# A change to a kernel

A Trainium2 kernel in Tile for eight cores. Each change is traced through the code before it is run; then its result is given, and at the end why.

## The inputs

From the reference program:

~~~python
kernel_name = 'mk_seq_preln_d1_jaxref_r4_01d07f'
~~~

The reference program's inputs, by name, type and shape, before any split over the cores:

~~~text
L0_attn_x: bfloat16 [16, 512, 256]
L0_attn_W_in: bfloat16 [768, 256]
L0_attn_W_out: bfloat16 [256, 384]
L0_attn_A_log: bfloat16 [384, 8]
L0_attn_B: bfloat16 [384, 8]
L0_attn_C: bfloat16 [384, 8]
L0_attn_ln_in_g: bfloat16 [256]
L0_attn_ln_in_b: bfloat16 [256]
L0_attn_ln_out_g: bfloat16 [256]
L0_attn_ln_out_b: bfloat16 [256]
L0_ffn_w1: bfloat16 [8, 1024, 256]
L0_ffn_w2: bfloat16 [8, 256, 512]
L0_ffn_router_w: bfloat16 [8, 256]
~~~

## The kernel

This version passes the check below.

~~~python
from concourse import mybir
import concourse.bass as bass
from concourse.dve_ops import TENSOR_MUL_SAT
from concourse.libnrt import PhysicalAddress
from concourse.replica_groups import get_dma_mask_from_physical, logical_to_physical_core_id
F32 = mybir.dt.float32
BF = mybir.dt.bfloat16
FH = mybir.dt.float16
U16 = mybir.dt.uint16
I32 = mybir.dt.int32
OP = mybir.AluOpType
AF = mybir.ActivationFunctionType
AX = mybir.AxisListType
D = 256
DI = 384
NG = 24
YS = 64.0
EPS = 1e-5
LN001 = -4.605170185988091
LN09 = -0.10536051565782628
TANH5 = 0.9999092042625951
def input_shard_spec():
    return {"L0_attn_x": (("core_a", "core_b", "hbm"), None, None)}
def kernel(tc, ins, outs):
    nc = tc.nc
    v, s, g, t = nc.vector, nc.scalar, nc.gpsimd, nc.tensor
    out = outs[0]
    x_d = ins["L0_attn_x"][:, :, :].flatten_outer_dims()
    with (
        tc.sbuf_pool(name="cst", bufs=1) as cp,
        tc.sbuf_pool(name="wrk", bufs=2) as wp,
        tc.psum_pool(name="ps", bufs=1) as pp,
    ):
        fctx = tc.sbuf_pool(name="front", bufs=1)
        fp = fctx.__enter__()
        keep = ("big", "every", "x2", "xb", "z2", "pos", "pw", "cnt0", "cnt1", "cnt2", "cnt3", "ixs0", "ixs1", "ixs2", "ixs3", "idb", "idh", "fin", "woutT", "gof",
                "rwT", "jr", "jm", "neghalf", "tri", "ones", "sel16", "e256", "rmp")
        def ct(shape, dt, name):
            return (cp if name in keep else fp).tile(shape, dt, name=name, tag=name)
        x = ct([128, 8, D], BF, "x")
        xv = x_d.rearrange("(c j) d -> c j d", j=8)
        nc.sync.dma_start(x[:, 0:4, :], xv[:, 0:4, :])
        nc.sync.dma_start(x[:, 4:8, :], xv[:, 4:8, :])
        winT = ct([128, 2, 768], BF, "winT")
        nc.sync.dma_start_transpose(winT[:], ins["L0_attn_W_in"][:, :])
        woutT = ct([128, 3, D], BF, "woutT")
        nc.sync.dma_start_transpose(woutT[:], ins["L0_attn_W_out"][:, :])
        big = ct([128, 5, 8192], FH, "big")
        w1v = [big[:, q, :].bitcast(BF).rearrange("p (e k f) -> p e k f", e=4, k=2) for q in (0, 2)]
        w2T = big[:, 4, :].bitcast(BF).rearrange("p (e m d) -> p e m d", e=8, m=4)
        for e in range(8):
            nc.sync.dma_start_transpose(w1v[e // 4][:, e % 4, :, :], ins["L0_ffn_w1"][e])
            nc.sync.dma_start_transpose(w2T[:, e, :, :], ins["L0_ffn_w2"][e])
        every = ct([128, 4, 8, 512], BF, "every")
        evf = every[:].rearrange("p q r f -> p (q r f)")
        g.memset(evf[:, 12288:16384], 0.0)
        g.memset(evf[:, 4608:6144], 0.0)
        def yv(q, a, n):
            return big[:, q, a : a + n]
        par = ct([16, 3, NG, 8], BF, "par")
        for i, n in enumerate(("L0_attn_A_log", "L0_attn_B", "L0_attn_C")):
            s.dma_start(par[:, i, :, :], ins[n][:, :].rearrange("(g p) d -> p g d", p=16))
        gb = ct([128, 2, 2], BF, "gb")
        for i, n in enumerate(("L0_attn_ln_in_g", "L0_attn_ln_in_b")):
            s.dma_start(gb[:, i, :], ins[n][:].rearrange("(k p) -> p k", p=128))
        rw = ct([8, D], BF, "rw")
        s.dma_start(rw[:], ins["L0_ffn_router_w"][:, :])
        gob = ct([128, 2, D], BF, "gob")
        for i, n in enumerate(("L0_attn_ln_out_g", "L0_attn_ln_out_b")):
            s.dma_start(gob[:, i, :], ins[n][:].unsqueeze(0).to_broadcast([128, D]))
        ramp = ct([128, 128], F32, "ramp")
        g.iota(ramp[:], [[1, 128]], base=0, channel_multiplier=-1, allow_small_or_imprecise_dtypes=True)
        idh = ct([128, 128], FH, "idh")
        v.tensor_scalar(idh[:], ramp[:], 0.0, None, OP.is_equal)
        idb = ct([128, 128], BF, "idb")
        v.tensor_scalar(idb[:], ramp[:], 0.0, None, OP.is_equal)
        r3 = ramp[:].rearrange("q (a b) -> q a b", b=16)
        eq = ct([128, 8, 16], F32, "eq")
        v.tensor_scalar(eq[:], r3, 0.0, None, OP.is_equal)
        dlt = ct([128, 16], F32, "dlt")
        v.tensor_reduce(dlt[:], eq[:].rearrange("q a b -> q b a"), AX.X, OP.add)
        jm = ct([128, 8], F32, "jm")
        v.tensor_reduce(jm[:], eq[:], AX.X, OP.add)
        jr = ct([128, 8], F32, "jr")
        g.iota(jr[:], [[1, 8]], base=0, channel_multiplier=0, allow_small_or_imprecise_dtypes=True)
        jj = ct([128, 8], F32, "jj")
        jcol = ct([128, 1], F32, "jcol")
        v.tensor_tensor(jj[:], jm[:], jr[:], OP.mult)
        v.tensor_reduce(jcol[:], jj[:], AX.X, OP.add)
        sg = ct([128, 8], F32, "sg")
        v.memset(sg[:], 1.0)
        v.memset(sg[:, 1::2], -1.0)
        sgp = ct([128, 1], F32, "sgp")
        v.tensor_tensor(jj[:], jm[:], sg[:], OP.mult)
        v.tensor_reduce(sgp[:], jj[:], AX.X, OP.add)
        m7 = ct([128, 1], F32, "m7")
        v.tensor_scalar(m7[:], jcol[:], -1.0, 7.0, OP.mult, OP.add)
        dj = ct([128, 8], F32, "dj")
        v.tensor_scalar(dj[:], jr[:], jcol[:], None, OP.subtract)
        msg = ct([128, 8], F32, "msg")
        v.tensor_scalar(msg[:], dj[:], 0.0, sgp[:], OP.is_ge, OP.mult)
        v.tensor_tensor(msg[:], msg[:], sg[:], OP.mult)
        v.tensor_scalar(dj[:], dj[:], 0.0, None, OP.max)
        jp1 = ct([128, 8], F32, "jp1")
        v.tensor_scalar(jp1[:], jr[:], 1.0, None, OP.add)
        tri = ct([128, 128], BF, "tri")
        v.tensor_scalar(tri[:], ramp[:], 0.0, None, OP.is_gt)
        ones = ct([128, 128], BF, "ones")
        v.memset(ones[:], 1.0)
        sel16 = ct([128, 128], F32, "sel16")
        v.tensor_copy(sel16[:].rearrange("c (a b) -> c a b", b=16), dlt[:].unsqueeze(1).to_broadcast([128, 8, 16]))
        e256 = ct([128, 8], F32, "e256")
        v.tensor_scalar(e256[:], jr[:], 256.0, -1.0, OP.mult, OP.add)
        rmp = ct([128, 256], FH, "rmp")
        g.iota(rmp[:], [[1, 256]], base=0, channel_multiplier=0, allow_small_or_imprecise_dtypes=True)
        sel = ct([16, 128], BF, "sel")
        v.tensor_copy(sel[:].rearrange("p (j q) -> p j q", q=16), idb[0:16, 0:16].unsqueeze(1).to_broadcast([16, 8, 16]))
        pA = pp.tile([128, 512], F32, name="pA", tag="g0")
        pB = pp.tile([128, 512], F32, name="pB", tag="g1")
        pf = par[:].rearrange("p i g d -> p (i g d)")
        t.matmul(pA[:, 0:384], sel[:], pf[:, 0:384], start=True, stop=True)
        t.matmul(pB[:, 0:192], sel[:], pf[:, 384:576], start=True, stop=True)
        lnd = ct([128, NG, 8], F32, "lnd")
        v.tensor_scalar(lnd[:].rearrange("q g d -> q (g d)"), pA[:, 0:192], LN001, 0.0, OP.max, OP.min)
        v.tensor_scalar(lnd[:], lnd[:], LN09, None, OP.add)
        bw = ct([128, NG, 8], F32, "bw")
        wv = ct([128, NG, 8], F32, "wv")
        s.activation(bw[:].rearrange("q g d -> q (g d)"), pA[:, 192:384], AF.Copy, scale=0.1 * YS)
        v.tensor_tensor(wv[:].rearrange("q g d -> q (g d)"), bw[:].rearrange("q g d -> q (g d)"), pB[:, 0:192], OP.mult)
        def dmul(eng, dst, vals, msk):
            eng.tensor_tensor(
                dst.rearrange("q g (a p) -> q (g a) p", p=16),
                vals[:].rearrange("q g a -> q (g a)").unsqueeze(2).to_broadcast([128, NG * 8, 16]),
                msk[:].unsqueeze(1).to_broadcast([128, NG * 8, 16]),
                OP.mult,
            )
        dltL = ct([128, 16], F32, "dltL")
        v.tensor_scalar(dltL[:], dlt[:], sgp[:], -1.0, OP.mult, OP.mult)
        eL = ct([128, NG, 8], F32, "eL")
        s.activation(eL[:], lnd[:], AF.Exp, scale=m7[:])
        Lm = yv(1, 0, 3072).rearrange("p (g c) -> p g c", g=NG)
        dmul(g, Lm, eL, dltL)
        tmp = ct([128, NG, 8], F32, "tmp")
        lnds = ct([128, NG], F32, "lnds")
        wds = ct([128, NG], F32, "wds")
        jmb = jm[:].unsqueeze(1).to_broadcast([128, NG, 8])
        v.tensor_tensor(tmp[:], lnd[:], jmb, OP.mult)
        v.tensor_reduce(lnds[:], tmp[:], AX.X, OP.add)
        v.tensor_tensor(tmp[:], wv[:], jmb, OP.mult)
        v.tensor_reduce(wds[:], tmp[:], AX.X, OP.add)
        e3 = ct([128, NG, 8], F32, "e3")
        v.tensor_tensor(e3[:], lnds[:].unsqueeze(2).to_broadcast([128, NG, 8]), jp1[:].unsqueeze(1).to_broadcast([128, NG, 8]), OP.mult)
        s.activation(e3[:], e3[:], AF.Exp)
        d8 = ct([128, NG], F32, "d8")
        v.tensor_copy(d8[:], e3[:, :, 7])
        D8 = evf[:, 0:3072].bitcast(FH).rearrange("p (g c) -> p g c", g=NG)
        s.activation(D8, d8[:].unsqueeze(2).to_broadcast([128, NG, 128]), AF.Copy)
        v.memset(D8.rearrange("q g (b c) -> q g b c", b=2)[:, :, :, 0], 0.0)
        v.tensor_tensor(e3[:], e3[:], wds[:].unsqueeze(2).to_broadcast([128, NG, 8]), OP.mult)
        sgn = ct([128, 8], F32, "sgn")
        v.tensor_scalar(sgn[:], sg[:], -1.0, None, OP.mult)
        v.tensor_tensor(e3[:], e3[:], sgn[:].unsqueeze(1).to_broadcast([128, NG, 8]), OP.mult)
        W3 = yv(1, 3072, 3072).rearrange("p (g c) -> p g c", g=NG)
        dmul(g, W3, e3, dlt)
        eK = evf[:, 3072:4608].bitcast(FH).rearrange("p (a f) -> p a f", a=8)
        for a in range(8):
            s.activation(eK[:, a, :], lnd[:].rearrange("q g d -> q (g d)"), AF.Exp, scale=dj[:, a : a + 1])
        v.tensor_tensor(eK[:], eK[:], wv[:].rearrange("q g d -> q (g d)").unsqueeze(1).to_broadcast([128, 8, NG * 8]), OP.mult)
        kv = ct([128, 8, NG], F32, "kv")
        v.tensor_reduce(kv[:], eK[:].rearrange("q a (g d) -> q a g d", d=8), AX.X, OP.add)
        kv2 = ct([128, NG, 8], F32, "kv2")
        v.tensor_tensor(kv2[:], kv[:].rearrange("q a g -> q g a"), msg[:].unsqueeze(1).to_broadcast([128, NG, 8]), OP.mult)
        Km = yv(3, 0, 3072).rearrange("p (g c) -> p g c", g=NG)
        dmul(v, Km, kv2, dlt)
        pR = pp.tile([128, 2, 8], BF, name="pR", tag="u0")
        rwT = ct([128, 2, 8], BF, "rwT")
        for k in range(2):
            t.transpose(pR[:, k, :], rw[:, k * 128 : (k + 1) * 128], idb[0:8, 0:8])
        v.tensor_copy(rwT[:], pR[:])
        gbf = ct([128, 2, 2], F32, "gbf")
        v.tensor_copy(gbf[:], gb[:])
        xb = ct([128, 8, D], F32, "xb")
        g.tensor_tensor(xb[:], x[:], gob[:, 1, :].unsqueeze(1).to_broadcast([128, 8, D]), OP.add)
        gof = ct([128, D], F32, "gof")
        v.tensor_copy(gof[:], gob[:, 0, :])
        neghalf = ct([128, 8], F32, "neghalf")
        v.memset(neghalf[:], -0.5)
        st1 = ct([128, 8, 6], F32, "st1")
        mv1 = ct([128, 8, 2], F32, "mv1")
        for j in range(8):
            v.bn_stats(st1[:, j, :], x[:, j, :])
            v.bn_aggr(mv1[:, j, :], st1[:, j, :])
        vv = ct([128, 8], F32, "vv")
        v.tensor_scalar(vv[:], mv1[:, :, 1], 1.0 + EPS, EPS * EPS, OP.mult, OP.add)
        r1 = ct([128, 8], F32, "r1")
        g.tensor_tensor(r1[:], vv[:], neghalf[:], OP.pow)
        nm1 = ct([128, 8], F32, "nm1")
        v.scalar_tensor_tensor(nm1[:], mv1[:, :, 0], -1.0, r1[:], OP.mult, OP.mult)
        xh = yv(3, 6144, 2048).rearrange("p (j d) -> p j d", j=8)
        for j in range(8):
            v.tensor_scalar(xh[:, j, :], x[:, j, :], r1[:, j : j + 1], nm1[:, j : j + 1], OP.mult, OP.add)
        xnT = yv(1, 6144, 2048).rearrange("p (k j c) -> p k j c", k=2, j=8)
        for k in range(2):
            for h in range(2):
                pT = pp.tile([128, 4, 128], FH, name="pT", tag="dy"[(h + k) % 2])
                for jj4 in range(4):
                    t.transpose(pT[:, jj4, :], xh[:, 4 * h + jj4, k * 128 : (k + 1) * 128], idh[:])
                o = xnT[:, k, 4 * h : 4 * h + 4, :]
                if h == 0:
                    s.activation(o, pT[:], AF.Identity, scale=gbf[:, 0, k : k + 1], bias=gbf[:, 1, k : k + 1])
                else:
                    v.tensor_scalar(o, pT[:], gbf[:, 0, k : k + 1], gbf[:, 1, k : k + 1], OP.mult, OP.add)
        X = evf[:, 6144:9216].bitcast(FH).rearrange("p (g j c) -> p g j c", g=NG, j=8)
        T = evf[:, 9216:12288].bitcast(FH).rearrange("p (g j c) -> p g j c", g=NG, j=8)
        for j in range(8):
            pX = pp.tile([128, 512], F32, name="pX", tag="g%d" % (j % 2))
            pG = pp.tile([128, 512], F32, name="pG", tag="u%d" % (j % 2))
            for k in range(2):
                t.matmul(pX[:, 0:384], xnT[:, k, j, :], winT[:, k, 0:384], start=(k == 0), stop=(k == 1))
            for k in range(2):
                t.matmul(pG[:, 0:384], xnT[:, k, j, :], winT[:, k, 384:768], start=(k == 0), stop=(k == 1))
            v.tensor_scalar(X[:, :, j, :], pX[:, 0:384].rearrange("c (g p) -> c g p", p=16), 5.0, -5.0, OP.min, OP.max)
            s.activation(T[:, :, j, :], pG[:, 0:384].rearrange("c (g p) -> c g p", p=16), AF.Tanh)
        Tf = T[:].rearrange("c g j p -> c (g j p)")
        for h in range(2):
            v.tensor_scalar(Tf[:, h * 1536 : h * 1536 + 1536], Tf[:, h * 1536 : h * 1536 + 1536], TANH5, -TANH5, OP.min, OP.max)
        xT = yv(3, 3072, 3072).rearrange("p (g c) -> p g c", g=NG)
        for q in range(3):
            pT2 = pp.tile([128, 8, 128], FH, name="pT2", tag="dy"[q % 2])
            for gg in range(8):
                t.transpose(pT2[:, gg, :], X[:, q * 8 + gg, :, :].rearrange("c j p -> c (j p)"), idh[:])
            o = xT[:, q * 8 : q * 8 + 8, :]
            i = pT2
            for half in range(2):
                if half == 0:
                    s.activation(o[:, 0:4], i[:, 0:4], AF.Copy)
                else:
                    v.tensor_copy(o[:, 4:8], i[:, 4:8])
        Z = ct([128, 8, NG, 16], FH, "Z")
        for q in range(6):
            pu = pp.tile([128, 512], F32, name="pu", tag="g%d" % (q % 2))
            for gg in range(4):
                gi = q * 4 + gg
                t.matmul(pu[:, gg * 128 : gg * 128 + 128], Lm[:, gi, :], xT[:, gi, :], start=True, stop=True)
            S = wp.tile([128, 513], FH, name="S", tag="S")
            v.tensor_tensor_scan(
                S[:, 1:513],
                D8[:, q * 4 : q * 4 + 4, :].rearrange("q g c -> q (g c)"),
                pu[:], 0.0, OP.mult, OP.add,
            )
            v.memset(S[:, 0:512].rearrange("q (a c) -> q a c", c=64)[:, :, 0], 0.0)
            py = pp.tile([128, 512], F32, name="py", tag="u%d" % (q % 2))
            for gg in range(4):
                gi = q * 4 + gg
                t.matmul(py[:, gg * 128 : gg * 128 + 128], xT[:, gi, :], Km[:, gi, :], start=True, stop=False)
                t.matmul(py[:, gg * 128 : gg * 128 + 128], S[:, gg * 128 : gg * 128 + 128], W3[:, gi, :], start=False, stop=True)
            yc = wp.tile([128, 512], FH, name="yc", tag="yc")
            v.tensor_scalar(yc[:], py[:], 5.0 * YS, -5.0 * YS, OP.min, OP.max)
            v.tensor_tensor(
                Z[:, :, q * 4 : q * 4 + 4, :].rearrange("c j g p -> c g j p"),
                yc[:].rearrange("c (g j p) -> c g j p", g=4, j=8),
                T[:, q * 4 : q * 4 + 4, :, :],
                OP.mult,
            )
        x2 = xb
        z2 = ct([128, 8, D], FH, "z2")
        pos = ct([128, 8, 8], F32, "pos")
        pw = ct([128, 8, 2], F32, "pw")
        cnt = [ct([1, 8], I32, "cnt%d" % h) for h in range(4)]
        ixs = [ct([128, 33], U16, "ixs%d" % h) for h in range(4)]
        for h in range(4):
            v.memset(ixs[h][:, 32:33], 0)
        def wt(shape, dt, name):
            return wp.tile(shape, dt, name=name, tag=name)
        def bc(ap, shape):
            return ap.to_broadcast(shape)
        def attn_out(h):
            js = [2 * h, 2 * h + 1]
            oc = wt([128, 2, D], F32, "oc")
            po = pp.tile([128, 2, D], F32, name="po", tag="a1")
            for i, j in enumerate(js):
                pz = pp.tile([128, 3, 128], FH, name="pz", tag="a0")
                for k in range(3):
                    t.transpose(pz[:, k, :], Z[:, j, 8 * k : 8 * k + 8, :].rearrange("c g p -> c (g p)"), idh[:])
                zT = wt([128, 3, 128], FH, "zT")
                s.activation(zT[:], pz[:], AF.Copy)
                for k in range(3):
                    t.matmul(po[:, i, :], zT[:, k, :], woutT[:, k, :], start=(k == 0), stop=(k == 2))
            v.tensor_scalar(oc[:], po[:], 5.0 * YS, -5.0 * YS, OP.min, OP.max)
            st = wt([128, 2, 6], F32, "st")
            mv = wt([128, 2, 2], F32, "mv")
            for i in range(2):
                v.bn_stats(st[:, i, :], oc[:, i, :])
                v.bn_aggr(mv[:, i, :], st[:, i, :])
            va = wt([128, 2], F32, "va")
            v.tensor_scalar(va[:], mv[:, :, 1], EPS * YS * YS, None, OP.add)
            ro = wt([128, 2], F32, "ro")
            g.tensor_tensor(ro[:], va[:], neghalf[:, 0:2], OP.pow)
            st2 = wt([128, 2, 6], F32, "st2")
            mv2 = wt([128, 2, 2], F32, "mv2")
            for i, j in enumerate(js):
                v.scalar_tensor_tensor(oc[:, i, :], oc[:, i, :], mv[:, i, 0:1], gof[:], OP.subtract, OP.mult)
            for i, j in enumerate(js):
                v.scalar_tensor_tensor(x2[:, j, :], oc[:, i, :], ro[:, i : i + 1], xb[:, j, :], OP.mult, OP.add)
                v.bn_stats(st2[:, i, :], x2[:, j, :])
                v.bn_aggr(mv2[:, i, :], st2[:, i, :])
            va2 = wt([128, 2], F32, "va2")
            v.tensor_scalar(va2[:], mv2[:, :, 1], EPS, None, OP.add)
            r2 = wt([128, 2], F32, "r2")
            g.tensor_tensor(r2[:], va2[:], neghalf[:, 0:2], OP.pow)
            nm2 = wt([128, 2], F32, "nm2")
            v.scalar_tensor_tensor(nm2[:], mv2[:, :, 0], -1.0, r2[:], OP.mult, OP.mult)
            lg = wt([128, 2, 8], F32, "lg")
            pz2 = pp.tile([128, 2, 2, 128], FH, name="pz2", tag="a0")
            for i, j in enumerate(js):
                s.activation(z2[:, j, :], x2[:, j, :], AF.Identity, scale=r2[:, i : i + 1], bias=nm2[:, i : i + 1])
                for k in range(2):
                    t.transpose(pz2[:, i, k, :], z2[:, j, k * 128 : k * 128 + 128], idh[:])
            z2T = wt([128, 2, 2, 128], FH, "z2T")
            s.activation(z2T[:], pz2[:], AF.Copy)
            pl = pp.tile([128, 2, 8], F32, name="pl", tag="a1")
            for i in range(2):
                for k in range(2):
                    t.matmul(pl[:, i, :], z2T[:, i, k, :], rwT[:, k, :], start=(k == 0), stop=(k == 1))
            v.tensor_copy(lg[:], pl[:])
            mx = wt([128, 2, 8], F32, "mx")
            mi = wt([128, 2, 8], U16, "mi")
            for i in range(2):
                v.max(mx[:, i, :], lg[:, i, :])
                v.max_index(mi[:, i, :], mx[:, i, :], lg[:, i, :])
            mk = wt([128, 2, 2, 8], F32, "mk")
            mif = wt([128, 2, 2], F32, "mif")
            v.tensor_copy(mif[:], mi[:, :, 0:2].rearrange("c j k -> c k j"))
            v.tensor_tensor(
                mk[:].rearrange("c k j e -> c (k j) e"), jr[:].unsqueeze(1).to_broadcast([128, 4, 8]),
                mif[:].rearrange("c k j -> c (k j)").unsqueeze(2).to_broadcast([128, 4, 8]), OP.is_equal,
            )
            msk = wt([128, 2, 8], BF, "msk")
            v.tensor_tensor(msk[:], mk[:, 0], mk[:, 1], OP.add)
            pp1 = pp.tile([128, 24], F32, name="pp1", tag="a0")
            for i in range(2):
                t.matmul(pp1[:, 16:24], ones[:], msk[:, i, :], start=(i == 0), stop=(i == 1))
            t.matmul(pp1[:, 0:8], tri[:], msk[:, 0, :], start=True, stop=True)
            t.matmul(pp1[:, 8:16], ones[:], msk[:, 0, :], start=True, stop=False)
            t.matmul(pp1[:, 8:16], tri[:], msk[:, 1, :], start=False, stop=True)
            v.tensor_scalar(cnt[h][:], pp1[0:1, 16:24], 1.0, None, OP.max)
            pr = wt([128, 2, 8], F32, "pr")
            ph = pos[:, 2 * h : 2 * h + 2, :].rearrange("c j e -> c (j e)")
            v.scalar_tensor_tensor(ph, pp1[:, 0:16], 1.0, msk[:].rearrange("c j e -> c (j e)"), OP.add, OP.mult)
            v.tensor_tensor(pr[:], pos[:, 2 * h : 2 * h + 2, :], e256[:].unsqueeze(1).to_broadcast([128, 2, 8]), OP.add)
            v.tensor_scalar(ph, ph, -1.0, None, OP.add)
            ix = wt([128, 4], F32, "ix")
            v.tensor_tensor(mk[:], mk[:], pr[:].unsqueeze(1).to_broadcast([128, 2, 2, 8]), OP.mult)
            v.tensor_reduce(ix[:], mk[:].rearrange("c k j e -> c (k j) e"), AX.X, OP.add)
            ixm = wt([128, 4, 8], F32, "ixm")
            v.tensor_tensor(
                ixm[:], ix[:].unsqueeze(2).to_broadcast([128, 4, 8]), jm[:].unsqueeze(1).to_broadcast([128, 4, 8]), OP.mult,
            )
            pi = pp.tile([128, 32], F32, name="pi", tag="a1")
            t.matmul(pi[:], sel16[:], ixm[:].rearrange("c a m -> c (a m)"), start=True, stop=True)
            v.tensor_copy(ixs[h][:, 0:32], pi[:])
            dl = wt([128, 2, 8], F32, "dl")
            v.tensor_tensor(dl[:], mx[:], bc(mx[:, :, 0:1], [128, 2, 8]), OP.subtract)
            th = wt([128, 2, 8], F32, "th")
            s.activation(th[:], dl[:], AF.Tanh, scale=0.5)
            den = wt([128, 2, 8], F32, "den")
            v.tensor_scalar(den[:], th[:], -1.0, 1.0, OP.mult, OP.add)
            v.reciprocal(den[:], den[:])
            ex = wt([128, 2, 8], F32, "ex")
            v.scalar_tensor_tensor(ex[:], th[:], 1.0, den[:], OP.add, OP.mult)
            sm = wt([128, 2], F32, "sm")
            v.tensor_reduce(sm[:], ex[:], AX.X, OP.add)
            v.reciprocal(sm[:], sm[:])
            v.tensor_tensor(pw[:, 2 * h : 2 * h + 2, :], ex[:, :, 0:2], sm[:].unsqueeze(2).to_broadcast([128, 2, 2]), OP.mult)
        fin = cp.tile([128, 8, D], BF, name="fin")
        ET = mybir.EngineType
        def moe(h):
            Yq = big[:, 1 + 2 * (h % 2), 0:4096]
            Y = Yq.rearrange("p (e n q) -> p e q n", e=8, q=2)
            why = "counts of 256 tokens, at least 1"
            sh = {}
            for eng, et, pats in ((t, ET.PE, 1), (v, ET.DVE, 3), (s, ET.Activation, 3)):
                _, n = nc.values_load_multi_w_load_instructions(
                    cnt[h][0:1, :], engines=[et], min_val=1, max_val=256, skip_runtime_bounds_check_because=why
                )
                for e in range(8):
                    regs = [eng.shape_register(3 * e + q) for q in range(pats)]
                    one = (1, n[e])
                    if eng is t:
                        shp = [[one]]
                    elif eng is v:
                        shp = [[one], [one, (256, 2)], [one, (264, 2)]]
                    else:
                        shp = [[one, (256, 2)], [one, (264, 2)], [(2, n[e]), (1, 2)]]
                    eng.move_shape(regs, shp)
                    sh[et, e] = regs
            zds = {}
            def disp(e):
                oh = wp.tile([128, 2, 256], BF, name="oh", tag="oh")
                r = sh[ET.DVE, e][0]
                for i in range(2):
                    v.tensor_scalar(
                        oh[:, i, :].shape_from_register(r), rmp[:].shape_from_register(r),
                        pos[:, 2 * h + i, e : e + 1], None, OP.is_equal,
                    )
                pd = pp.tile([128, 2, 256], F32, name="pd", tag="d")
                r = sh[ET.PE, e][0]
                for k in range(2):
                    for i in range(2):
                        t.matmul(
                            pd[:, k, :].shape_from_register(r), z2[:, 2 * h + i, k * 128 : k * 128 + 128],
                            oh[:, i, :].shape_from_register(r), start=(i == 0), stop=(i == 1),
                        )
                zd = wp.tile([128, 2, 256], BF, name="zd", tag="zd")
                r = sh[ET.Activation, e][0]
                s.activation(zd[:].shape_from_register(r), pd[:].shape_from_register(r), AF.Copy)
                zds[e] = zd
            def w2(e, a1s):
                py = pp.tile([128, 2, 256], F32, name="py", tag="y")
                r = sh[ET.PE, e][0]
                for hh in range(2):
                    for m in range(4):
                        t.matmul(
                            py[:, hh, :].shape_from_register(r), w2T[:, e, m, hh * 128 : hh * 128 + 128],
                            a1s[m // 2][:, m % 2, :].shape_from_register(r), start=(m == 0), stop=(m == 3),
                        )
                r = sh[ET.Activation, e]
                s.activation(Y[:, e].shape_from_register(r[2]), py[:].shape_from_register(r[0]), AF.Copy)
            disp(0)
            pend = None
            for e in range(8):
                if e < 7:
                    disp(e + 1)
                zd = zds[e]
                r = sh[ET.PE, e][0]
                ra = sh[ET.Activation, e]
                rd = sh[ET.DVE, e]
                a1s = []
                for mm in range(2):
                    pg = pp.tile([128, 2, 256], F32, name="pg", tag="g%d" % mm)
                    pu = pp.tile([128, 2, 256], F32, name="pu", tag="u%d" % mm)
                    for p_, off in ((pg, 0), (pu, 512)):
                        for m2 in range(2):
                            o = off + (2 * mm + m2) * 128
                            for k in range(2):
                                t.matmul(
                                    p_[:, m2, :].shape_from_register(r), w1v[e // 4][:, e % 4, k, o : o + 128],
                                    zd[:, k, :].shape_from_register(r), start=(k == 0), stop=(k == 1),
                                )
                    si = wp.tile([128, 2, 264], FH, name="si", tag="si")
                    s.activation(si[:, :, 0:256].shape_from_register(ra[1]), pg[:].shape_from_register(ra[0]), AF.Silu)
                    a1 = wp.tile([128, 2, 256], BF, name="a1", tag="a1%d" % mm)
                    v.custom_op(
                        TENSOR_MUL_SAT, out=a1[:].shape_from_register(rd[1]), in0=pu[:].shape_from_register(rd[1]),
                        in1=si[:, :, 0:256].shape_from_register(rd[2]), s0=3.0e38, s1=-3.0e38,
                    )
                    a1s.append(a1)
                if pend:
                    w2(*pend)
                pend = (e, a1s)
            w2(*pend)
            G = wt([128, 516], F32, "G")
            g.indirect_copy(G[:], Yq.bitcast(F32), ixs[h][:], i_know_this_is_slow=True)
            Gh = G[:].bitcast(FH).rearrange("p (n q) -> p n q", q=2)
            for i in range(2):
                j = 2 * h + i
                pc = pp.tile([128, 2, 2, 128], F32, name="pc", tag="a%d" % i)
                for k in range(2):
                    for hh in range(2):
                        o = k * 256 + i * 128
                        t.matmul(pc[:, k, hh, :], Gh[:, o : o + 128, hh], idh[:], start=True, stop=True)
                f1 = wt([128, D], F32, "f1")
                v.scalar_tensor_tensor(f1[:], pc[:, 0].rearrange("c a b -> c (a b)"), pw[:, j, 0:1], x2[:, j, :], OP.mult, OP.add)
                v.scalar_tensor_tensor(fin[:, j, :], pc[:, 1].rearrange("c a b -> c (a b)"), pw[:, j, 1:2], f1[:], OP.mult, OP.add)
            send(h)
        def send(h):
            mine = fin[:, 2 * h : 2 * h + 2, :].rearrange("c j d -> c (j d)")
            if h == 0:
                cc.wait_entry_barrier(synchronizes=[fin[:]])
            for arm in tc.SwitchCoreId([ET.Pool], n=128):
                rank = arm.logical % 8
                root = arm.logical - rank
                me, dst = [logical_to_physical_core_id(q) for q in (arm.logical, root)]
                pa = PhysicalAddress.from_phys(dst)
                if rank:
                    cc.remote_dma(
                        every[:, h, rank, :], mine, remote_sem=cc.sems[h], pid=pa.pnc, routing_id=pa.rid,
                        dma_engine_mask=get_dma_mask_from_physical(me, dst),
                    )
                else:
                    n = sum(get_dma_mask_from_physical(logical_to_physical_core_id(root + q), dst).bit_count() for q in range(1, 8))
                    cc.wait_inc(cc.sems[h], n, acquire=[every[:, h, 1:8, :]])
            ov = out[:, :, :].flatten_outer_dims().rearrange("(r c j) d -> c r j d", r=8, j=8)[:, :, 2 * h : 2 * h + 2, :]
            nc.sync.dma_start(out=ov[:, 0], in_=mine.rearrange("c (j d) -> c j d", j=2))
            nc.sync.dma_start(out=ov[:, 1:8], in_=every[:, h, 1:8, :].rearrange("c r (j d) -> c r j d", j=2))
        with tc.collective(replica_groups=[list(range(8))], shared_outs=[every[:]], sems=4) as cc:
            attn_out(0)
            attn_out(1)
            moe(0)
            attn_out(2)
            moe(1)
            attn_out(3)
            moe(2)
            moe(3)
        fctx.__exit__(None, None, None)
~~~

## The check

Each version is built for the chip and then run in the instruction-level simulator with its race detector on. The run must end, and the outputs must be finite and agree with the reference within bounds. A version can fail by a data race, a semaphore race, a deadlock, NaN or inf, wrong values, a read of memory that it has not written, or a refusal by the build. The simulator fills memory that was never written with NaN and refuses most reads of bytes that still belong to an earlier tile. Tile gives a tile its slot at its first write; tiles of one tag take their slots in the order in which the code first writes them, while other ready work may be reordered; a deadlock over slots is found when the kernel is built.

## Change 1, to the kernel above

~~~diff
--- before.py
+++ after.py
@@ -266,7 +266,7 @@
         z2 = ct([128, 8, D], FH, "z2")
         pos = ct([128, 8, 8], F32, "pos")
         pw = ct([128, 8, 2], F32, "pw")
-        cnt = [ct([1, 8], I32, "cnt%d" % h) for h in range(4)]
+        cnt = [ct([1, 16], I32, "cnt%d" % h) for h in range(2)]
         ixs = [ct([128, 33], U16, "ixs%d" % h) for h in range(4)]
         for h in range(4):
             v.memset(ixs[h][:, 32:33], 0)
@@ -277,9 +277,9 @@
         def attn_out(h):
             js = [2 * h, 2 * h + 1]
             oc = wt([128, 2, D], F32, "oc")
-            po = pp.tile([128, 2, D], F32, name="po", tag="a1")
+            po = pp.tile([128, 2, D], F32, name="po", tag="gu"[h % 2] + "0")
             for i, j in enumerate(js):
-                pz = pp.tile([128, 3, 128], FH, name="pz", tag="a0")
+                pz = pp.tile([128, 3, 128], FH, name="pz", tag="a%d" % (j % 2))
                 for k in range(3):
                     t.transpose(pz[:, k, :], Z[:, j, 8 * k : 8 * k + 8, :].rearrange("c g p -> c (g p)"), idh[:])
                 zT = wt([128, 3, 128], FH, "zT")
@@ -298,10 +298,14 @@
             g.tensor_tensor(ro[:], va[:], neghalf[:, 0:2], OP.pow)
             st2 = wt([128, 2, 6], F32, "st2")
             mv2 = wt([128, 2, 2], F32, "mv2")
+            nm = wt([128, 2], F32, "nm")
+            v.scalar_tensor_tensor(nm[:], mv[:, :, 0], -1.0, ro[:], OP.mult, OP.mult)
+            for i in range(2):
+                s.activation(oc[:, i, :], oc[:, i, :], AF.Identity, scale=ro[:, i : i + 1], bias=nm[:, i : i + 1])
+            g.tensor_tensor(oc[:], oc[:], gof[:].unsqueeze(1).to_broadcast([128, 2, D]), OP.mult)
+            x2h = x2[:, 2 * h : 2 * h + 2, :]
+            v.tensor_tensor(x2h, oc[:], x2h, OP.add)
             for i, j in enumerate(js):
-                v.scalar_tensor_tensor(oc[:, i, :], oc[:, i, :], mv[:, i, 0:1], gof[:], OP.subtract, OP.mult)
-            for i, j in enumerate(js):
-                v.scalar_tensor_tensor(x2[:, j, :], oc[:, i, :], ro[:, i : i + 1], xb[:, j, :], OP.mult, OP.add)
                 v.bn_stats(st2[:, i, :], x2[:, j, :])
                 v.bn_aggr(mv2[:, i, :], st2[:, i, :])
             va2 = wt([128, 2], F32, "va2")
@@ -310,81 +314,90 @@
             g.tensor_tensor(r2[:], va2[:], neghalf[:, 0:2], OP.pow)
             nm2 = wt([128, 2], F32, "nm2")
             v.scalar_tensor_tensor(nm2[:], mv2[:, :, 0], -1.0, r2[:], OP.mult, OP.mult)
-            lg = wt([128, 2, 8], F32, "lg")
-            pz2 = pp.tile([128, 2, 2, 128], FH, name="pz2", tag="a0")
+            pz2 = pp.tile([128, 2, 2, 128], FH, name="pz2", tag="dy"[h % 2])
             for i, j in enumerate(js):
                 s.activation(z2[:, j, :], x2[:, j, :], AF.Identity, scale=r2[:, i : i + 1], bias=nm2[:, i : i + 1])
                 for k in range(2):
                     t.transpose(pz2[:, i, k, :], z2[:, j, k * 128 : k * 128 + 128], idh[:])
             z2T = wt([128, 2, 2, 128], FH, "z2T")
             s.activation(z2T[:], pz2[:], AF.Copy)
-            pl = pp.tile([128, 2, 8], F32, name="pl", tag="a1")
+            if h % 2 == 0:
+                pl_[0] = pp.tile([128, 4, 8], F32, name="pl", tag="gu"[(h // 2) % 2] + "1")
             for i in range(2):
                 for k in range(2):
-                    t.matmul(pl[:, i, :], z2T[:, i, k, :], rwT[:, k, :], start=(k == 0), stop=(k == 1))
-            v.tensor_copy(lg[:], pl[:])
-            mx = wt([128, 2, 8], F32, "mx")
-            mi = wt([128, 2, 8], U16, "mi")
-            for i in range(2):
+                    t.matmul(pl_[0][:, 2 * (h % 2) + i, :], z2T[:, i, k, :], rwT[:, k, :], start=(k == 0), stop=(k == 1))
+        pl_ = [None]
+        def router(q):
+            lg = wt([128, 4, 8], F32, "lg")
+            v.tensor_copy(lg[:], pl_[0][:])
+            mx = wt([128, 4, 8], F32, "mx")
+            mi = wt([128, 4, 8], U16, "mi")
+            for i in range(4):
                 v.max(mx[:, i, :], lg[:, i, :])
                 v.max_index(mi[:, i, :], mx[:, i, :], lg[:, i, :])
-            mk = wt([128, 2, 2, 8], F32, "mk")
-            mif = wt([128, 2, 2], F32, "mif")
+            mk = wt([128, 2, 4, 8], F32, "mk")
+            mif = wt([128, 2, 4], F32, "mif")
             v.tensor_copy(mif[:], mi[:, :, 0:2].rearrange("c j k -> c k j"))
             v.tensor_tensor(
-                mk[:].rearrange("c k j e -> c (k j) e"), jr[:].unsqueeze(1).to_broadcast([128, 4, 8]),
-                mif[:].rearrange("c k j -> c (k j)").unsqueeze(2).to_broadcast([128, 4, 8]), OP.is_equal,
+                mk[:].rearrange("c k j e -> c (k j) e"), jr[:].unsqueeze(1).to_broadcast([128, 8, 8]),
+                mif[:].rearrange("c k j -> c (k j)").unsqueeze(2).to_broadcast([128, 8, 8]), OP.is_equal,
             )
-            msk = wt([128, 2, 8], BF, "msk")
+            msk = wt([128, 4, 8], BF, "msk")
             v.tensor_tensor(msk[:], mk[:, 0], mk[:, 1], OP.add)
-            pp1 = pp.tile([128, 24], F32, name="pp1", tag="a0")
+            m4 = msk[:].rearrange("c (h i) e -> c h i e", i=2)
+            pp1 = pp.tile([128, 48], F32, name="pp1", tag="a0")
+            rk = pp1[:, 0:32].rearrange("c (h i e) -> c h i e", h=2, i=2)
             for i in range(2):
-                t.matmul(pp1[:, 16:24], ones[:], msk[:, i, :], start=(i == 0), stop=(i == 1))
-            t.matmul(pp1[:, 0:8], tri[:], msk[:, 0, :], start=True, stop=True)
-            t.matmul(pp1[:, 8:16], ones[:], msk[:, 0, :], start=True, stop=False)
-            t.matmul(pp1[:, 8:16], tri[:], msk[:, 1, :], start=False, stop=True)
-            v.tensor_scalar(cnt[h][:], pp1[0:1, 16:24], 1.0, None, OP.max)
-            pr = wt([128, 2, 8], F32, "pr")
-            ph = pos[:, 2 * h : 2 * h + 2, :].rearrange("c j e -> c (j e)")
-            v.scalar_tensor_tensor(ph, pp1[:, 0:16], 1.0, msk[:].rearrange("c j e -> c (j e)"), OP.add, OP.mult)
-            v.tensor_tensor(pr[:], pos[:, 2 * h : 2 * h + 2, :], e256[:].unsqueeze(1).to_broadcast([128, 2, 8]), OP.add)
-            v.tensor_scalar(ph, ph, -1.0, None, OP.add)
-            ix = wt([128, 4], F32, "ix")
-            v.tensor_tensor(mk[:], mk[:], pr[:].unsqueeze(1).to_broadcast([128, 2, 2, 8]), OP.mult)
-            v.tensor_reduce(ix[:], mk[:].rearrange("c k j e -> c (k j) e"), AX.X, OP.add)
-            ixm = wt([128, 4, 8], F32, "ixm")
+                t.matmul(pp1[:, 32:48].rearrange("c (h e) -> c h e", h=2), ones[:], m4[:, :, i, :], start=(i == 0), stop=(i == 1))
+            t.matmul(rk[:, :, 0, :], tri[:], m4[:, :, 0, :], start=True, stop=True)
+            t.matmul(rk[:, :, 1, :], ones[:], m4[:, :, 0, :], start=True, stop=False)
+            t.matmul(rk[:, :, 1, :], tri[:], m4[:, :, 1, :], start=False, stop=True)
+            v.tensor_scalar(cnt[q][:], pp1[0:1, 32:48], 1.0, None, OP.max)
+            pr = wt([128, 4, 8], F32, "pr")
+            p4 = pos[:, 4 * q : 4 * q + 4, :]
+            ph = p4.rearrange("c j e -> c (j e)")
+            v.scalar_tensor_tensor(pr[:].rearrange("c j e -> c (j e)"), pp1[:, 0:32], 1.0, msk[:].rearrange("c j e -> c (j e)"), OP.add, OP.mult)
+            v.tensor_scalar(ph, pr[:].rearrange("c j e -> c (j e)"), -1.0, None, OP.add)
+            v.tensor_tensor(pr[:], pr[:], e256[:].unsqueeze(1).to_broadcast([128, 4, 8]), OP.add)
+            ix = wt([128, 2, 4], F32, "ix")
+            v.tensor_tensor(mk[:], mk[:], pr[:].unsqueeze(1).to_broadcast([128, 2, 4, 8]), OP.mult)
+            v.tensor_reduce(ix[:].rearrange("c k j -> c (k j)"), mk[:].rearrange("c k j e -> c (k j) e"), AX.X, OP.add)
+            ixm = wt([128, 8, 8], F32, "ixm")
             v.tensor_tensor(
-                ixm[:], ix[:].unsqueeze(2).to_broadcast([128, 4, 8]), jm[:].unsqueeze(1).to_broadcast([128, 4, 8]), OP.mult,
+                ixm[:], ix[:].rearrange("c k j -> c (k j)").unsqueeze(2).to_broadcast([128, 8, 8]),
+                jm[:].unsqueeze(1).to_broadcast([128, 8, 8]), OP.mult,
             )
-            pi = pp.tile([128, 32], F32, name="pi", tag="a1")
-            t.matmul(pi[:], sel16[:], ixm[:].rearrange("c a m -> c (a m)"), start=True, stop=True)
-            v.tensor_copy(ixs[h][:, 0:32], pi[:])
-            dl = wt([128, 2, 8], F32, "dl")
-            v.tensor_tensor(dl[:], mx[:], bc(mx[:, :, 0:1], [128, 2, 8]), OP.subtract)
-            th = wt([128, 2, 8], F32, "th")
+            pi = pp.tile([128, 2, 2, 16], F32, name="pi", tag="a1")
+            t.matmul(pi[:].rearrange("c k h m -> c (k h m)"), sel16[:], ixm[:].rearrange("c a m -> c (a m)"), start=True, stop=True)
+            for hh in range(2):
+                v.tensor_copy(ixs[2 * q + hh][:, 0:32].rearrange("c (k m) -> c k m", k=2), pi[:, :, hh, :])
+            dl = wt([128, 4, 8], F32, "dl")
+            v.tensor_tensor(dl[:], mx[:], bc(mx[:, :, 0:1], [128, 4, 8]), OP.subtract)
+            th = wt([128, 4, 8], F32, "th")
             s.activation(th[:], dl[:], AF.Tanh, scale=0.5)
-            den = wt([128, 2, 8], F32, "den")
+            den = wt([128, 4, 8], F32, "den")
             v.tensor_scalar(den[:], th[:], -1.0, 1.0, OP.mult, OP.add)
             v.reciprocal(den[:], den[:])
-            ex = wt([128, 2, 8], F32, "ex")
-            v.scalar_tensor_tensor(ex[:], th[:], 1.0, den[:], OP.add, OP.mult)
-            sm = wt([128, 2], F32, "sm")
+            ex = wt([128, 4, 8], F32, "ex")
+            v.tensor_scalar(ex[:], th[:], 1.0, None, OP.add)
+            v.tensor_tensor(ex[:], ex[:], den[:], OP.mult)
+            sm = wt([128, 4], F32, "sm")
             v.tensor_reduce(sm[:], ex[:], AX.X, OP.add)
             v.reciprocal(sm[:], sm[:])
-            v.tensor_tensor(pw[:, 2 * h : 2 * h + 2, :], ex[:, :, 0:2], sm[:].unsqueeze(2).to_broadcast([128, 2, 2]), OP.mult)
+            v.tensor_tensor(pw[:, 4 * q : 4 * q + 4, :], ex[:, :, 0:2], sm[:].unsqueeze(2).to_broadcast([128, 4, 2]), OP.mult)
         fin = cp.tile([128, 8, D], BF, name="fin")
         ET = mybir.EngineType
-        def moe(h):
-            Yq = big[:, 1 + 2 * (h % 2), 0:4096]
-            Y = Yq.rearrange("p (e n q) -> p e q n", e=8, q=2)
-            why = "counts of 256 tokens, at least 1"
-            sh = {}
+        why = "counts of 256 tokens, at least 1"
+        sh = {}
+        def shapes(h):
             for eng, et, pats in ((t, ET.PE, 1), (v, ET.DVE, 3), (s, ET.Activation, 3)):
                 _, n = nc.values_load_multi_w_load_instructions(
-                    cnt[h][0:1, :], engines=[et], min_val=1, max_val=256, skip_runtime_bounds_check_because=why
+                    cnt[h // 2][0:1, 8 * (h % 2) : 8 * (h % 2) + 8], engines=[et], min_val=1, max_val=256,
+                    skip_runtime_bounds_check_because=why,
                 )
                 for e in range(8):
-                    regs = [eng.shape_register(3 * e + q) for q in range(pats)]
+                    base = 8 * h + e if eng is t else 3 * e + 8 * 0
+                    regs = [eng.shape_register(base + q) for q in range(pats)]
                     one = (1, n[e])
                     if eng is t:
                         shp = [[one]]
@@ -393,75 +406,75 @@
                     else:
                         shp = [[one, (256, 2)], [one, (264, 2)], [(2, n[e]), (1, 2)]]
                     eng.move_shape(regs, shp)
-                    sh[et, e] = regs
-            zds = {}
-            def disp(e):
-                oh = wp.tile([128, 2, 256], BF, name="oh", tag="oh")
-                r = sh[ET.DVE, e][0]
+                    sh[et, h, e] = regs
+        def Yq(h):
+            return big[:, 1 + 2 * (h % 2), 0:4096]
+        ohs, zds, a1s = {}, {}, {}
+        def onehot(h, e):
+            oh = wp.tile([128, 2, 256], BF, name="oh", tag="oh%d" % (e % 2))
+            r = sh[ET.DVE, h, e][0]
+            for i in range(2):
+                v.tensor_scalar(
+                    oh[:, i, :].shape_from_register(r), rmp[:].shape_from_register(r),
+                    pos[:, 2 * h + i, e : e + 1], None, OP.is_equal,
+                )
+            ohs[h, e] = oh
+        def disp(h, e):
+            pd = pp.tile([128, 2, 256], F32, name="pd", tag="d")
+            r = sh[ET.PE, h, e][0]
+            oh = ohs[h, e]
+            for k in range(2):
                 for i in range(2):
-                    v.tensor_scalar(
-                        oh[:, i, :].shape_from_register(r), rmp[:].shape_from_register(r),
-                        pos[:, 2 * h + i, e : e + 1], None, OP.is_equal,
+                    t.matmul(
+                        pd[:, k, :].shape_from_register(r), z2[:, 2 * h + i, k * 128 : k * 128 + 128],
+                        oh[:, i, :].shape_from_register(r), start=(i == 0), stop=(i == 1),
                     )
-                pd = pp.tile([128, 2, 256], F32, name="pd", tag="d")
-                r = sh[ET.PE, e][0]
-                for k in range(2):
-                    for i in range(2):
-                        t.matmul(
-                            pd[:, k, :].shape_from_register(r), z2[:, 2 * h + i, k * 128 : k * 128 + 128],
-                            oh[:, i, :].shape_from_register(r), start=(i == 0), stop=(i == 1),
-                        )
-                zd = wp.tile([128, 2, 256], BF, name="zd", tag="zd")
-                r = sh[ET.Activation, e][0]
-                s.activation(zd[:].shape_from_register(r), pd[:].shape_from_register(r), AF.Copy)
-                zds[e] = zd
-            def w2(e, a1s):
-                py = pp.tile([128, 2, 256], F32, name="py", tag="y")
-                r = sh[ET.PE, e][0]
-                for hh in range(2):
-                    for m in range(4):
-                        t.matmul(
-                            py[:, hh, :].shape_from_register(r), w2T[:, e, m, hh * 128 : hh * 128 + 128],
-                            a1s[m // 2][:, m % 2, :].shape_from_register(r), start=(m == 0), stop=(m == 3),
-                        )
-                r = sh[ET.Activation, e]
-                s.activation(Y[:, e].shape_from_register(r[2]), py[:].shape_from_register(r[0]), AF.Copy)
-            disp(0)
-            pend = None
-            for e in range(8):
-                if e < 7:
-                    disp(e + 1)
-                zd = zds[e]
-                r = sh[ET.PE, e][0]
-                ra = sh[ET.Activation, e]
-                rd = sh[ET.DVE, e]
-                a1s = []
-                for mm in range(2):
-                    pg = pp.tile([128, 2, 256], F32, name="pg", tag="g%d" % mm)
-                    pu = pp.tile([128, 2, 256], F32, name="pu", tag="u%d" % mm)
-                    for p_, off in ((pg, 0), (pu, 512)):
-                        for m2 in range(2):
-                            o = off + (2 * mm + m2) * 128
-                            for k in range(2):
-                                t.matmul(
-                                    p_[:, m2, :].shape_from_register(r), w1v[e // 4][:, e % 4, k, o : o + 128],
-                                    zd[:, k, :].shape_from_register(r), start=(k == 0), stop=(k == 1),
-                                )
-                    si = wp.tile([128, 2, 264], FH, name="si", tag="si")
-                    s.activation(si[:, :, 0:256].shape_from_register(ra[1]), pg[:].shape_from_register(ra[0]), AF.Silu)
-                    a1 = wp.tile([128, 2, 256], BF, name="a1", tag="a1%d" % mm)
-                    v.custom_op(
-                        TENSOR_MUL_SAT, out=a1[:].shape_from_register(rd[1]), in0=pu[:].shape_from_register(rd[1]),
-                        in1=si[:, :, 0:256].shape_from_register(rd[2]), s0=3.0e38, s1=-3.0e38,
+            zd = wp.tile([128, 2, 256], BF, name="zd", tag="zd")
+            r = sh[ET.Activation, h, e][0]
+            s.activation(zd[:].shape_from_register(r), pd[:].shape_from_register(r), AF.Copy)
+            zds[h, e] = zd
+        def w1(h, e):
+            zd = zds[h, e]
+            r = sh[ET.PE, h, e][0]
+            ra = sh[ET.Activation, h, e]
+            rd = sh[ET.DVE, h, e]
+            for mm in range(2):
+                pg = pp.tile([128, 2, 256], F32, name="pg", tag="g%d" % mm)
+                pu = pp.tile([128, 2, 256], F32, name="pu", tag="u%d" % mm)
+                for p_, off in ((pg, 0), (pu, 512)):
+                    for m2 in range(2):
+                        o = off + (2 * mm + m2) * 128
+                        for k in range(2):
+                            t.matmul(
+                                p_[:, m2, :].shape_from_register(r), w1v[e // 4][:, e % 4, k, o : o + 128],
+                                zd[:, k, :].shape_from_register(r), start=(k == 0), stop=(k == 1),
+                            )
+                si = wp.tile([128, 2, 264], FH, name="si", tag="si")
+                s.activation(si[:, :, 0:256].shape_from_register(ra[1]), pg[:].shape_from_register(ra[0]), AF.Silu)
+                a1 = wp.tile([128, 2, 256], BF, name="a1", tag="a1%d" % mm)
+                v.custom_op(
+                    TENSOR_MUL_SAT, out=a1[:].shape_from_register(rd[1]), in0=pu[:].shape_from_register(rd[1]),
+                    in1=si[:, :, 0:256].shape_from_register(rd[2]), s0=3.0e38, s1=-3.0e38,
+                )
+                a1s[h, e, mm] = a1
+        def w2(h, e):
+            py = pp.tile([128, 2, 256], F32, name="py", tag="y")
+            r = sh[ET.PE, h, e][0]
+            for hh in range(2):
+                for m in range(4):
+                    t.matmul(
+                        py[:, hh, :].shape_from_register(r), w2T[:, e, m, hh * 128 : hh * 128 + 128],
+                        a1s[h, e, m // 2][:, m % 2, :].shape_from_register(r), start=(m == 0), stop=(m == 3),
                     )
-                    a1s.append(a1)
-                if pend:
-                    w2(*pend)
-                pend = (e, a1s)
-            w2(*pend)
-            G = wt([128, 516], F32, "G")
-            g.indirect_copy(G[:], Yq.bitcast(F32), ixs[h][:], i_know_this_is_slow=True)
-            Gh = G[:].bitcast(FH).rearrange("p (n q) -> p n q", q=2)
+            r = sh[ET.Activation, h, e]
+            Y = Yq(h).rearrange("p (e n q) -> p e q n", e=8, q=2)
+            s.activation(Y[:, e].shape_from_register(r[2]), py[:].shape_from_register(r[0]), AF.Copy)
+        Gs = {}
+        def gather(h):
+            Gs[h] = wt([128, 516], F32, "G")
+            g.indirect_copy(Gs[h][:], Yq(h).bitcast(F32), ixs[h][:], i_know_this_is_slow=True)
+        def combine(h):
+            Gh = Gs[h][:].bitcast(FH).rearrange("p (n q) -> p n q", q=2)
             for i in range(2):
                 j = 2 * h + i
                 pc = pp.tile([128, 2, 2, 128], F32, name="pc", tag="a%d" % i)
@@ -472,7 +485,33 @@
                 f1 = wt([128, D], F32, "f1")
                 v.scalar_tensor_tensor(f1[:], pc[:, 0].rearrange("c a b -> c (a b)"), pw[:, j, 0:1], x2[:, j, :], OP.mult, OP.add)
                 v.scalar_tensor_tensor(fin[:, j, :], pc[:, 1].rearrange("c a b -> c (a b)"), pw[:, j, 1:2], f1[:], OP.mult, OP.add)
-            send(h)
+        def moe():
+            seq = [(h, e) for h in range(4) for e in range(8)]
+            shapes(0)
+            onehot(*seq[0])
+            disp(*seq[0])
+            onehot(*seq[1])
+            for i, (h, e) in enumerate(seq):
+                if i + 1 < 32:
+                    disp(*seq[i + 1])
+                w1(h, e)
+                if i:
+                    w2(*seq[i - 1])
+                if h and e == 0:
+                    gather(h - 1)
+                if h and e == 5:
+                    combine(h - 1)
+                    send(h - 1)
+                if e == 6 and h < 3:
+                    pass
+                if i + 2 < 32:
+                    if seq[i + 2][1] == 0:
+                        shapes(seq[i + 2][0])
+                    onehot(*seq[i + 2])
+            w2(3, 7)
+            gather(3)
+            combine(3)
+            send(3)
         def send(h):
             mine = fin[:, 2 * h : 2 * h + 2, :].rearrange("c j d -> c (j d)")
             if h == 0:
@@ -494,12 +533,10 @@
             nc.sync.dma_start(out=ov[:, 0], in_=mine.rearrange("c (j d) -> c j d", j=2))
             nc.sync.dma_start(out=ov[:, 1:8], in_=every[:, h, 1:8, :].rearrange("c r (j d) -> c r j d", j=2))
         with tc.collective(replica_groups=[list(range(8))], shared_outs=[every[:]], sems=4) as cc:
-            attn_out(0)
-            attn_out(1)
-            moe(0)
-            attn_out(2)
-            moe(1)
-            attn_out(3)
-            moe(2)
-            moe(3)
+            for q in range(2):
+                attn_out(2 * q)
+                attn_out(2 * q + 1)
+                router(q)
+            with tc.manual_schedule(engines={ET.PE, ET.Activation, ET.DVE}):
+                moe()
         fctx.__exit__(None, None, None)
~~~

### Trace

1. The diff, hunk by hunk.
- `cnt` goes from four [1,8] tiles to two [1,16] tiles.
- `po` moves to tags g0/u0, and `pz` alternates a0/a1.
- The out-norm becomes `nm`, an Activation affine per half, a Pool multiply by `gof`, and a Vector add into `x2h`.
- `pz2` moves to tags d/y. `pl` becomes [128,4,8] on g1/u1 and is shared by two `attn_out` calls.
- `router(q)` handles four column blocks at once: `pp1` [128,48] on a0, `pi` on a1, and the tiles `lg` through `sm` double in size.
- `shapes(h)` is split out. PE register base is `8 * h + e`; Vector and Activation base is `3 * e + 8 * 0`. Keys become `(et, h, e)`.
- `onehot`, `disp`, `w1`, `w2`, `gather` and `combine` are split. `oh` gets two tags.
- `moe()` runs one 32-trip software pipeline under `manual_schedule` of PE, Activation and DVE.

2. Out-norm. `nm = mean * -1 * ro`, so `oc*ro + nm = (oc - mean)*ro`; times `gof`, plus `x2h`, which is `xb`. This equals the removed expression. `ro` is written by `g.tensor_tensor(ro[:], va[:], neghalf[:, 0:2], OP.pow)` before its use. The Pool multiply has only SBUF operands. It closes at the added lines.

3. PSUM tags. The tags g0, g1, u0, u1, d, y, a0 and a1 are eight banks of 2 KiB. `po` is [128,2,256] F32, exactly 2 KiB. `pl` for q=0 sits in g1 and is first written in `attn_out(0)`; `attn_out(1)` uses u0 for `po`, y for `pz2` and a0/a1 for `pz`, so nothing asks for g1 in between. For q=1, `pl` is in u1. Does a second `start` in `pl` spoil an open group? Each group of two k steps ends before the next opens, so clearing bits in the bank touches no open sum. The Trainium skill's page on PSUM says that only bits, not data, are cleared by the first matmul.

4. `pp1`. Columns 32:48 close first (i=0, 1), then rank 0, then rank 1 with its two steps. `rk[:, :, 0, :]` names columns 0:8 and 16:24; `rk[:, :, 1, :]` names 8:16 and 24:32. Moving operand `m4[:, :, 0, :]` is 2 by 8, matching. No two groups are open at once. `cnt[q]` receives columns 32:48 as (h, e), and `shapes` reads `8 * (h % 2)` onward of `cnt[h // 2]`: for h=3 that is cnt[1][8:16], right.

5. Indices. `ix` is [k, j] with j = 2*hh + i; `ixm` flattens as (k, j, m), 64 columns. `pi` is [k, hh, 16], with 16 = i*8 + m. `ixs[2q+hh]` takes k*16 + i*8 + m, the same order the old 32 columns had. `pr` is formed before `e256` is added, and `ph` is `pr - 1` of the same product. Values match.

6. Pipeline order. Trip 0: `disp(0,1)`, `w1(0,0)`, then `onehot(0,2)`. `zd` has two slots, and `zd(0,1)` is written while `zd(0,0)` is still needed: two live. `oh0` receives (0,0), (0,2) and so on, two slots. `a1` of trip i is written before `w2` of trip i-1 reads its own: two live. `gather(h-1)` follows `w2(h-1,7)` at e=0. Bank d is freed by the Activation copy that precedes the next `disp` in the code. No circular slot wait appears here.

7. Shape registers. Do the Vector and Activation registers survive until their last use? Vector and Activation ids are 3e, 3e+1, 3e+2 for every h, since `8 * 0` adds nothing. PE ids are 8h+e, distinct up to 31. `shapes(h')` is called when `seq[i + 2][1] == 0`. First such trip: i=6, (h,e)=(0,6), where seq[8]=(1,0), so `shapes(1)` runs at the end of trip 6.

8. What still has to run for h=0 after trip 6? Trip 7 issues `disp(1,0)`, `w1(0,7)` and `w2(0,6)`; trip 8 issues `w2(0,7)`. By hand:
- `w1(0,7)`: `r = sh[ET.PE, 0, 7]`, register 7, count n(0,7). `ra` is Activation 21 to 23 and `rd` is Vector 21 to 23, and `shapes(1)` has loaded n(1,7) into both sets.
- `w2(0,6)`: PE register 6 is n(0,6), but Activation 18 and 20 hold n(1,6).
- `w2(0,7)`: PE register 7 is n(0,7), Activation 21 and 23 hold n(1,7).
The keys `sh[et, h, e]` are separate, but the registers they name are the same.

9. Could reordering hide this? `tc.manual_schedule(engines={ET.PE, ET.Activation, ET.DVE})` wraps `moe()`, by its name keeping code order on those engines, and in code order the moves come first. If moves were instead ordered by dependencies, saving the old values would have to be shown; no printed line does so.

10. Consequence at trip 7. `pg` and `pu` have n(0,7) columns written in each half by the matmuls.
- If n(1,7) > n(0,7): `s.activation(si..., pg[:].shape_from_register(ra[0]), AF.Silu)` reads columns n(0,7) to n(1,7)-1, which this tile never received. They belong to earlier users of g0.
- If n(1,7) < n(0,7): `a1` gets only n(1,7) columns, and `w2(0,7)` on PE reads n(0,7) columns. The rest of that slot is left from `a1(0,5)`.
Both directions read bytes of an earlier tile. Only equal counts escape, and the counts are data-dependent sums over 256 tokens. The same clash recurs for e=6 (evacuation of `py`) and at h=1 and h=2.

11. Short `Y` writes in `w2(0,6)` would also leave stale `Yq` words for `gather(0)`, giving wrong values. These come later than step 10's reads, or beside them.

12. Remaining places. Doubled router tiles and one more `oh` tag add a few KiB, small. Whether PE shape register 31 exists is not shown: the passing code used at most 21 on PE and 23 elsewhere, and the Trainium skill does not say. `combine` at e=5 uses a0/a1, idle by then. `send` waits per-h semaphores as before.

13. Weighing. The strongest finding is the overwrite of Activation and Vector registers 18 to 23 while two experts of the previous half are still in flight. PE keeps the old counts, so lengths disagree. The forecast is a refused read of stale or unwritten bytes around (0,7); wrong values would be the outcome if such reads went unnoticed.

Verdict before the run: it reads memory that it has not written, or goes out of bounds (chance of passing: 4 in 100).

### Result

The version read memory that it had not written, or went out of bounds.

~~~text
concourse.bass_interp.WorkerFailure: Worker process crashed during simulation: 1 (exit code 1), 2 (exit code 1), 3 (exit code 1), 4 (exit code 1), 5 (exit code 1), 6 (exit code 1), 7 (exit code 1), 8 (exit code 1)
Worker 1 raised RuntimeError: Attempt to read data for psum tensor pg_1686 (id: 104) accessed memory that's potentially conflicting with
- po_724 (line 280, id: 50)
- pg_1419 (line 442, id: 98)
~~~

## Trying a fix

Steps 8 and 10 found it. Counting PSUM tiles from `pA`, ids 98 and 104 are the g0 `pg` of `w1(0,6)` and `w1(0,7)`, id 50 `attn_out(2)`'s `po`. The two experts in flight need registers outside the next eight: a ring of ten triples, repeating at every half.

~~~diff
--- before.py
+++ after.py
@@ -397,5 +397,5 @@
                 )
                 for e in range(8):
-                    base = 8 * h + e if eng is t else 3 * e + 8 * 0
+                    base = 8 * h + e if eng is t else 3 * ((8 * h + e) % 10)
                     regs = [eng.shape_register(base + q) for q in range(pats)]
                     one = (1, n[e])
~~~

`shapes(h)` replaces experts 8h-10 to 8h-3 of the pipeline. It runs after `w2` of expert 8h-3, so 8h-2 and 8h-1 keep their triples and all three engines agree on the count. Ids reach 29 on Vector and Activation; PE already built with 31, so likely they exist. The margin is exact and rests on code order. A second fault in later halves, in `combine` or in `send`, may have been hidden. Chance of passing: 82 in 100.

The patched version passed the check.

The run confirms that ids 24 to 29 exist on Vector and Activation and that no second fault was hidden; the patched version was not run on a chip. The patch cures the fault and gives up nothing of the change. "repeating at every half" misdescribes the ring: the halves start at triples 0, 8, 6 and 4. By code order, moving each expert's shapes to just before its `onehot` would also do.

## Why change 1 failed

A shape register may be reloaded only after the last instruction in code order that uses its old count. Separate keys in `sh` do not give that. Before the change, each `moe(h)` ended with its last `w2` before the next one loaded its counts, so the same numbers served every half: 24 on Vector and Activation, eight on PE.

On a chip the over-long read alone only fills columns that `ixs` never selects. But a smaller n(1,7) leaves the `Y` writes of `w2(0,7)` short, and stale `Yq` words for `gather(0)` give wrong values (not run).

The trace in hindsight. The forecast was right, and by the real cause; steps 7, 8 and 10 decided it and hold. Step 9 rested on the name `manual_schedule`, which the printed lines do not define; the result fits its reading. Step 12's doubt whether PE register 31 exists is answered by the passing run, since the patched version still uses it. Step 11's short `Y` writes have the same register cause, and the repair removes them too.

To carry over. When a software pipeline starts loading the next round's shape registers, list the register numbers per engine and find the last instruction of the old round that uses each one. Separate dictionary keys do not make separate registers.
